# A change to a kernel

A Trainium2 kernel in raw Bass. Each change is traced through the code before it is run; then its result is given, and at the end why.

## The inputs

From the reference program:

~~~python
kernel_name = 'mk_flamingo_gated_d4_seqx_r4_7c7bfb'
~~~

The reference program's inputs, by name, type and shape:

~~~text
x: float32 [4, 512, 256]
ctx_1024: float32 [4, 1024, 256]
mask_BxSxS2_bf1: bool [4, 512, 1024]
g_xattn: float32 [4]
g_ffn: float32 [4]
L0_xattn_wq: float32 [256, 256]
L0_xattn_bq: float32 [256]
L0_xattn_wk: float32 [256, 256]
L0_xattn_bk: float32 [256]
L0_xattn_wv: float32 [256, 256]
L0_xattn_bv: float32 [256]
L0_xattn_wo: float32 [256, 256]
L0_xattn_bo: float32 [256]
L0_ffn_w1: float32 [1024, 256]
L0_ffn_b1: float32 [1024]
L0_ffn_w2: float32 [256, 1024]
L0_ffn_b2: float32 [256]
L1_xattn_Wq: float32 [16, 256, 16]
L1_xattn_bq: float32 [16, 16]
L1_xattn_Wk: float32 [16, 256, 16]
L1_xattn_bk: float32 [16, 16]
L1_xattn_Wv: float32 [16, 256, 16]
L1_xattn_bv: float32 [16, 16]
L1_xattn_Wo: float32 [256, 256]
L1_xattn_bo: float32 [256]
L1_ffn_kernel: bfloat16 [256, 256]
L1_ffn_input_scale: float32 [1]
L1_ffn_kernel_scale: float32 [1]
L1_ffn_bias: bfloat16 [256]
L2_xattn_W: float32 [256, 256]
L2_xattn_b: float32 [256]
L2_ffn_W_r: float32 [256, 256]
L2_ffn_W_k: float32 [256, 256]
L2_ffn_W_v: float32 [256, 256]
L2_ffn_mu_r: float32 [256]
L2_ffn_mu_k: float32 [256]
L3_xattn_Wq: float32 [256, 256]
L3_xattn_bq: float32 [256]
L3_xattn_Wk: float32 [256, 256]
L3_xattn_bk: float32 [256]
L3_xattn_Wv: float32 [256, 256]
L3_xattn_bv: float32 [256]
L3_xattn_Wo: float32 [256, 256]
L3_xattn_bo: float32 [256]
L3_ffn_Wqkv: float32 [6, 256, 3072]
L3_ffn_q_scale: float32 [6, 64]
L3_ffn_k_scale: float32 [6, 64]
L3_ffn_Wo: float32 [6, 1024, 256]
L3_ffn_ln_g: float32 [6, 256]
L3_ffn_ln_b: float32 [6, 256]
L3_ffn_W1: float32 [6, 256, 1364]
L3_ffn_b1: float32 [6, 1364]
L3_ffn_W2: float32 [6, 682, 256]
L3_ffn_b2: float32 [6, 256]
~~~

## The kernel

This version passes the check below. Parts that the changes do not touch are left out, as marked.

~~~python
from contextlib import ExitStack
import numpy as np
import concourse.bass as bass
from concourse import mybir
ALU = mybir.AluOpType
ACT = mybir.ActivationFunctionType
AX = mybir.AxisListType
F32 = mybir.dt.float32
F32R = mybir.dt.float32r
BF16 = mybir.dt.bfloat16
FP8 = mybir.dt.float8e4
U8 = mybir.dt.uint8
I32 = mybir.dt.int32
P = 128
B, S, S2, D = 4, 512, 1024, 256
C = D // P
H = 16
HD = D // H
QT = S // P
# ... lines 20 to 29 left out
DEPTH, LHD, WIN = 6, 64, 64
INNER = H * LHD
HID = int(D * 4 * 2 / 3)
HT = -(-HID // P)
# ... lines 34 to 50 left out
        self.parts, self.count, self.nth, self.place, self.now = list(parts), {}, {}, {}, 0
        for i, (stage, u) in enumerate(self.parts):
# ... lines 53 to 57 left out
        for self.now, (stage, u) in enumerate(self.parts):
# ... lines 59 to 74 left out
class Waiting:
    def __init__(self, engine):
        self.engine, self.met = engine, {}
    def wait_ge(self, sem, value):
        if self.met.get(sem.name, 0) < value:
            self.engine.wait_ge(sem, value)
            self.met[sem.name] = value
# ... lines 82 to 90 left out
UNITS = [(L, b) for L in (0, 1, 3) for b in range(B)]
# ... lines 92 to 94 left out
def first_order():
    turn = {}
    def put(t, *parts):
        turn.setdefault(t, []).extend(parts)
# ... lines 99 to 126 left out
        for t, stage in zip(at, ("ln0", "ln1", "ls", "ln2", "ln3")):
# ... lines 128 to 133 left out
    def heads_out(t0, u, at):
        for m, (first, last) in enumerate(at):
            put(t0 + first, ("wp", u + (m,)))
            put(t0 + last, ("wo", u + (m,)))
            put(t0 + last + 1, ("wr", u + (m,)))
# ... lines 139 to 150 left out
        for c, at in enumerate(((7, 8, 9, 10, 11), (9, 11, 12, 13, 14))):
# ... lines 152 to 193 left out
    for n, u in enumerate(UNITS):
        t0 = 64 * n
# ... lines 196 to 205 left out
        if n:
            heads_out(t0, UNITS[n - 1], ((31, 32), (34, 35)) if among else ((28, 30), (31, 32)))
        put(t0 + 63, *({4: [("wl", "L1_o")], 8: [("wl", "L3_o")]}.get(n, [])))
    for j, x in enumerate(signs):
        put(j * 62 // 30, *x)
    for b in range(B):
        steps(64 * (6 + b), "s2p", [(b, qt) for qt in range(QT)], range(31, 51, 5))
    put(64 * 5 + 40, ("wl", "L2_ff"), ("wl", "L2_att"))
# ... lines 214 to 220 stand in the diff
    put(end + 40, ("kp", 3))
    for b, t in ((0, end - 30), (1, end - 24)):
        put(t, ("nx", b))
    put(end + 2, ("nw", 0), ("nw", 1))
    put(end + 5, ("nr", 0), ("nw", 2))
    gelu_turns = {t for t in turn for p in turn[t] if p[0] == "gl"}
    def place(t):
        late = 3 if t - 1 in gelu_turns else 0
        return sorted(turn[t], key=lambda p: {"E": late, "M": 1}.get(p[0], 2) if t >= 0 else 2)
    busy = {"PV", "pj", "va", "wp", "wo", "f0a", "f0p", "f0b", "m1", "ep", "s2p", "s2", "t2", "v2p", "v2", "k2", "r2", "r3"}
    order = Order(p for t in sorted(turn) for p in place(t))
    order.halved = [p[1] for t in sorted(turn) for p in place(t) if p[0] == "E" and not busy & {q[0] for q in turn[t]}]
    return order
def first_part(nc, a, at, s):
    tensor, vector, scalar, gpsimd, sync = nc.tensor, nc.vector, nc.scalar, nc.gpsimd, nc.sync
    PE, V, A, G, SP = at.PE, at.V, at.A, at.G, at.SP
    X, gates, vec, sm, psum, tokens = at.X, at.gates, at.vec, at.sm, at.psum, at.tokens
    ident, ident_b, ones_mean = at.ident, at.ident_b, at.ones_mean
    order = first_order()
    S_ = {name: s(name) for name in (
        "ln0_pool ln1_pe ln1_dve gl_act f0a_dve fr_pool ln1_act ln1_pool ln2_pe ln2_dve ln2_pool ln3_pe ln3_dve pj_pe pj_f pj_act pj_pool pk_act pk_pool va_pe va_dve mc_act M_pe M_dve Eh_act sha_dve "
        "sh_pe sh_dve E_pe E_act PV_pe T_act R_dve T_pool wo_pe wo_act wr_pool bA_act bP_pe bP_act bS_act bS_pool "
        "f0a_pe f0b_pe f0b_act qw_dve qa_act qd_dve q1_pool m1_pe m1_act m1_dve ep_pe ep_act s2_pe s2_dve s2_act s3_dve s4_act t2_pe t2_act "
        "v2_pe v2_dve mw_act mx_dve k2_pe k2_relu k2_act r2_pe r2_dve r2_act r3_pe r3_dve r3_pool cp_dve "
        "att_in wo_in ff_in l2_in kept cx_in cx2_in ctok_in").split()}
    at.kept = S_["kept"]
# ... lines 247 to 254 left out
    with ExitStack() as p1:
# ... lines 256 to 336 left out
        one = plan(order, (6, 7),
                   lambda p: whole(p) + ([("acc", p[1][:3])] if p[0] == "PV" and p[1][3] == 0 else []),
                   lambda p: leaves(p, CLOSES) + ([(("acc", p[1]), "T_act")] if p[0] == "T" else []))
# ... lines 340 to 343 left out
        def bank(key):
            return psum[:, one[key][0], :]
        def pair(key):
            return psum[:, two[key][0]:two[key][0] + 2, :]
        def buf(key):
            return work[:, works[key][0], :]
        def left(got, key, waits):
            before = got[key][1]
            if before:
                waits.wait_ge(S_[before[0]], before[1])
# ... lines 354 to 359 left out
        at_ = order.at
# ... lines 361 to 374 left out
        def ctx_tokens(n, of=cx):
            return [of[:, c, n * S:(n + 1) * S] for c in range(C)]
        def tensor_program():
            for stage, u in order.walk():
                if stage == "ln1":
                    PE.wait_ge(S_["ln0_pool"], at_("ln0", u))
                    left(one, ("ln1", u), PE)
                    tensor.matmul(bank(("ln1", u)), ones_mean[:, :], buf(("ln", u, 0)), start=True, stop=True).then_inc(S_["ln1_pe"], 1)
# ... lines 383 to 534 left out
                elif stage == "t2":
                    PE.wait_ge(S_["s4_act"], at_("s3", u))
                    for kt in range(KT):
                        part = slice(kt % 4 * P, (kt % 4 + 1) * P)
# ... lines 539 to 598 left out
        def vector_program():
# ... lines 600 to 602 left out
            for stage, u in order.walk():
# ... lines 604 to 613 left out
                elif stage == "ln2":
                    V.wait_ge(S_["ln2_pe"], at_("ln2", u))
                    vector.tensor_scalar(ln_stats[:, 0, :], bank(("ln2", u))[:, 0:QT], EPS, None, ALU.add).then_inc(S_["ln2_dve"], 1)
# ... lines 617 to 621 left out
                elif stage == "va":
                    L, b, k2 = u
                    n = unit_of[L, b]
                    if n:
                        V.wait_ge(S_["PV_pe"], at_("PV", UNITS[n - 1] + (3, 2 * k2 + 1)))
# ... lines 627 to 648 left out
                elif stage == "sha":
# ... lines 650 to 657 left out
                    vector.tensor_tensor(mx[:, 0:16], mx[:, 0:16], mx[:, 32:48], ALU.add).then_inc(S_["sha_dve"], 1)
# ... lines 659 to 682 left out
                elif stage == "f0a":
# ... lines 684 to 687 left out
                    vector.tensor_scalar(hidden[:, i, :], bank(("f0a", u)), vec("L0_b1", i), None, ALU.add).then_inc(S_["f0a_dve"], 1)
                elif stage == "qw":
                    if u == 0:
                        V.wait_ge(S_["ff_in"], 48)
                        V.wait_ge(S_["f0b_pe"], 2 * B)
# ... lines 693 to 719 left out
                elif stage == "q1":
                    step.join()
                    vector.tensor_tensor(big, big, lo8, ALU.add).then_inc(S_["qd_dve"], 1)
                elif stage == "m2":
                    b, m = u
                    V.wait_ge(S_["m1_act"], at_("m1", u))
                    vector.scalar_tensor_tensor(out=tokens(b, m), in0=yq[:, S:2 * S], scalar=gates[:, 5:6], in1=tokens(b, m),
                                                op0=ALU.mult, op1=ALU.add).then_inc(S_["m1_dve"], 1)
# ... lines 728 to 754 left out
                elif stage == "r2":
                    V.wait_ge(S_["r2_pe"], at_("r2", u))
                    left(works, ("sg", u), V)
                    vector.tensor_scalar(buf(("sg", u)), bank(("r2", u)), -80.0, None, ALU.max).then_inc(S_["r2_dve"], 1)
# ... lines 759 to 773 left out
                elif stage == "nr":
                    V.wait_ge(early["rt_in"], 16 + 32)
# ... lines 776 to 788 left out
        def scalar_program():
            for stage, u in order.walk():
# ... lines 791 to 811 left out
                elif stage == "pc":
# ... lines 813 to 816 left out
                    scalar.activation(parts[:, i % 3, 0, :], buf(("f", u)), ACT.Copy).then_inc(S_["pj_act"], 1)
                elif stage == "pk":
                    i = at_("pj", u) - 1
                    A.wait_ge(S_["pj_pool"], at_("pc", u))
                    scalar.activation(parts[:, i % 3, 1, :], buf(("f", u)), ACT.Copy).then_inc(S_["pk_act"], 1)
# ... lines 822 to 874 left out
                elif stage == "T":
# ... lines 876 to 878 left out
                    if n > 3:
                        A.wait_ge(S_["wo_pe"], at_("wo", UNITS[n // 4 - 1] + (1,)))
# ... lines 881 to 909 left out
                elif stage == "ep":
                    b, m, n = u
                    A.wait_ge(S_["ep_pe"], at_("ep", u))
                    A.wait_ge(S_["f0b_pe"], 2 * B)
# ... lines 914 to 917 left out
                elif stage == "sx":
                    b, qt = u
                    A.wait_ge(S_["s2_dve"], at_("s2", u))
                    if qt:
                        A.wait_ge(S_["t2_pe"], at_("t2", (b, qt - 1)))
# ... lines 923 to 928 left out
                elif stage == "tc":
                    b, qt = u
                    A.wait_ge(S_["t2_pe"], at_("t2", u))
# ... lines 932 to 946 left out
        def added_left(waits):
            i = order.now
            for st, u in reversed(order.parts[:i]):
                if st in ("wo", "f0b"):
                    done, sem = {"wo": ("wr", "wr_pool"), "f0b": ("fr", "fr_pool")}[st]
                    waits.wait_ge(S_[sem], at_(done, u))
                    break
        def gpsimd_program():
            pool_step = at.pool_step
            for stage, u in order.walk():
                if stage == "ln0":
                    L, b = u
                    if x_after(L, b):
                        sem, st, w = x_after(L, b)
                        G.wait_ge(S_[sem], at_(st, w))
                    elif b:
                        G.wait_ge(at.x_in, 16 * C * B)
                    else:
                        G.wait_ge(at.x_in, 16 * C)
                    left(works, ("ln", u, 0), G)
                    gpsimd.tensor_tensor(buf(("ln", u, 0)), tokens(b, 0), tokens(b, 1), ALU.add).then_inc(S_["ln0_pool"], 1)
                elif stage == "ls":
                    G.wait_ge(S_["ln1_act"], at_("ls", u))
                    sq = [buf(("ln", u, c)) for c in range(C)]
                    gpsimd.tensor_tensor(sq[0], sq[0], sq[1], ALU.add).then_inc(S_["ln1_pool"], 1)
                elif stage == "bS":
# ... lines 973 to 976 left out
                    G.wait_ge(S_["bP_act"], at_("bP", k))
                    G.wait_ge(S_["bS_act"], at_("bS", u))
# ... lines 979 to 982 left out
                    gpsimd.tensor_tensor(w, w, sg, ALU.add).then_inc(S_["bS_pool"], 1)
                elif stage == "ln2":
                    G.wait_ge(S_["ln2_dve"], at_("ln2", u))
                    gpsimd.tensor_tensor(ln_stats[:, 1, :], ln_stats[:, 0, :], minus_half, ALU.pow).then_inc(S_["ln2_pool"], 1)
                elif stage == "pc":
                    i = at_("pj", u) - 1
                    f = buf(("f", u))
                    G.wait_ge(S_["pj_act"], at_("pc", u))
                    gpsimd.tensor_tensor(f, f, parts[:, i % 3, 0, :], ALU.subtract).then_inc(S_["pj_pool"], 1)
                elif stage == "pk":
                    i = at_("pj", u) - 1
                    G.wait_ge(S_["pk_act"], at_("pk", u))
                    gpsimd.tensor_tensor(parts[:, i % 3, 2, :], buf(("f", u)), parts[:, i % 3, 1, :],
                                         ALU.subtract).then_inc(S_["pk_pool"], 1)
                elif stage == "nx":
                    G.wait_ge(early["xs_act"], at_("nx", u))
# ... lines 999 to 1001 left out
                elif stage == "nw":
                    these = slice(u * STAGED, (u + 1) * STAGED)
                    G.wait_ge(early["lq_dve"], at_("nw", u))
                    gpsimd.tensor_tensor(nxt.w_lo[:, 0, these], nxt.staged[:, u % 2, :], nxt.w_hi[:, 0, these].bitcast(F32),
                                         ALU.subtract).then_inc(early["lq_pool"], 1)
                elif stage == "wr":
                    L, b, m = u
                    G.wait_ge(S_["wo_act"], at_("wo", u))
                    gpsimd.tensor_tensor(tokens(b, m), tokens(b, m), added[:, :], ALU.add).then_inc(S_["wr_pool"], 1)
                elif stage == "fr":
                    b, m = u
                    G.wait_ge(S_["f0b_act"], at_("f0b", u))
                    gpsimd.tensor_tensor(tokens(b, m), tokens(b, m), added[:, :], ALU.add).then_inc(S_["fr_pool"], 1)
                elif stage == "q1":
                    big, aux = qwork[1], spare[u[1]]
                    G.wait_ge(S_["qd_dve"], at_("q1", u))
                    pool_step(gpsimd.tensor_tensor(aux, aux, aux, ALU.subtract))
                    pool_step.join()
                    gpsimd.tensor_tensor(xq[:, u[1], :], big, aux, ALU.add).then_inc(S_["q1_pool"], 1)
                elif stage == "r3":
                    b, m = u
                    G.wait_ge(S_["r3_dve"], at_("r3", u))
                    gpsimd.tensor_tensor(tokens(b, m), tokens(b, m), buf(("sg", u)), ALU.add).then_inc(S_["r3_pool"], 1)
                elif stage == "R" and u[3] == QT - 1:
                    L, b, g, i = u
                    n = group_of[L, b, g]
                    G.wait_ge(S_["R_dve"], n + 1)
                    gpsimd.tensor_tensor(outs[:, g, :], outs[:, g, :], sums[:, :], ALU.mult).then_inc(S_["T_pool"], 1)
        def sync_program():
            for stage, u in order.walk():
                if stage == "wl":
                    if u in ("L0_att", "L1_att", "L3_att"):
                        L = int(u[1])
                        if L:
                            done = (0, 3) if L == 1 else (1, 3)
                            SP.wait_ge(S_["pj_pe"], at_("pj", done + (5,)))
                            SP.wait_ge(S_["va_pe"], at_("va", done + (3,)))
                            SP.wait_ge(S_["va_dve"], at_("va", done + (3,)))
                        sync.dma_start(w_att[:, 0:6 * D], a[u][:, 0:6 * D]).then_inc(S_["att_in"], 16)
                        sync.dma_start(w_att[:, 6 * D:7 * D], a["bv"][:, (0, 1, None, 2)[L], :]).then_inc(S_["att_in"], 16)
                    elif u in ("L0_o", "L1_o", "L3_o"):
                        L = int(u[1])
                        if L:
                            SP.wait_ge(S_["wo_pe"], at_("wo", (0 if L == 1 else 1, 3, 1)))
# ... lines 1046 to 1050 left out
                    elif u == "L2_ff":
                        SP.wait_ge(S_["f0b_pe"], 2 * B)
# ... lines 1053 to 1059 left out
                elif stage == "cx":
                    b, n = u[1], unit_of[u]
                    if n:
                        SP.wait_ge(S_["va_pe"], at_("va", UNITS[n - 1] + (3,)))
                    for c in range(C):
                        sync.dma_start(cx[:, c, :], a["ctxT"][c * P:(c + 1) * P, b, :]).then_inc(S_["cx_in"], 16)
                elif stage == "pk":
# ... lines 1067 to 1070 left out
                    SP.wait_ge(S_["pk_pool"], at_("pk", u))
                    sync.dma_start(dram[m * P:(m + 1) * P, :, n * S:(n + 1) * S], parts[:, i % 3, :, :]).then_inc(parts_out[i % 3], 16)
                elif stage == "st":
                    L, b, g = u
                    n = group_of[u]
                    for j in range(3 * (g // 2), 3 * (g // 2) + 3):
                        i = at_("pj", (L, b, j)) - 1
                        SP.wait_ge(parts_out[i % 3], 16 * (i // 3 + 1))
                    if n > 2:
                        SP.wait_ge(S_["E_pe"], at_("E", GROUPS[n - 3] + (KT - 1, 1)))
# ... lines 1081 to 1088 left out
                elif stage == "sh":
                    n = group_of[u]
                    SP.wait_ge(S_["sh_dve"], at_("sh", u))
# ... lines 1092 to 1094 left out
                elif stage == "ml":
                    b, i = u
                    j = at_("ml", u) - 1
                    if j > 1:
                        SP.wait_ge(S_["mc_act"], j - 1)
# ... lines 1100 to 1105 left out
                elif stage == "xl":
                    b = u
                    if b:
                        SP.wait_ge(S_["v2_pe"], at_("v2", (b - 1, QT - 1)))
                    SP.wait_ge(S_["q1_pool"], at_("q1", (b, 1)))
                    SP.wait_ge(S_["m1_dve"], at_("m2", (b, 1)))
                    for c in range(C):
                        sync.dma_start(cx2[:, c, :], a["ctxT"][c * P:(c + 1) * P, b, :]).then_inc(S_["cx2_in"], 16)
                elif stage == "xt":
                    b = u
                    if b:
                        SP.wait_ge(S_["v2_pe"], at_("v2", (b - 1, QT - 1)))
                    SP.wait_ge(S_["q1_pool"], at_("q1", (b, 1)))
                    sync.dma_start(ctok, a["ctx"][b].rearrange("(t p) n -> p t n", p=P)).then_inc(S_["ctok_in"], 16)
                elif stage == "nw":
                    for sem, n in arena_free:
                        SP.wait_ge(S_[sem], n)
                    if u > 1:
                        SP.wait_ge(early["lq_pool"], u - 1)
                    sync.dma_start(nxt.staged[:, u % 2, :], a["quads"][0, 0][:, u * STAGED:(u + 1) * STAGED]).then_inc(at.staged_in[u % 2], 16)
                elif stage == "nr":
                    for sem, n in masks_free:
                        SP.wait_ge(S_[sem], n)
                    sync.dma_start(nxt.band[:, :, :, :], a["band"]).then_inc(early["rt_in"], 16)
                    sync.dma_start(nxt.rotary[:, 0], a["rotary"]).then_inc(early["rt_in"], 16)
                    sync.dma_start(nxt.scales[:, :, :], a["qk_scale"][0]).then_inc(early["rt_in"], 16)
                elif stage == "kp":
                    b = u
                    SP.wait_ge(S_["wr_pool"], at_("wr", (3, b, 1)))
                    if b:
                        SP.wait_ge(S_["kept"], 16 * C * b)
                    for c in range(C):
                        sync.dma_start(at.x_kept[c * P:(c + 1) * P, b, :], tokens(b, c)).then_inc(S_["kept"], 16)
        tensor_program()
        vector_program()
        scalar_program()
# ... lines 1142 to 1147 stand in the diff
QW = C * 3 * 4 * LHD
FW = C * 2 * HT * P + HT * D
COLS = 3 * 4 * LHD
STAGED = 512
HALF = LHD // 2
MOVES = 2
def weights_of(d, g, b):
# ... lines 1155 to 1160 stand in the diff
        turn.setdefault(t, []).extend(parts)
    def load(t, step, name, chunks):
        for n, j in enumerate(chunks):
            put(t + n * step, ("lq", name + (j,)))
    halves = [((0, 0), (1, 0), (1, 1), (0, 1), (2, 0), (3, 0), (3, 1), (2, 1)), ((2, 2), (3, 2), (3, 3), (2, 3), (0, 2), (1, 2), (1, 3), (0, 3))]
    units = [(d, g, b) for d in range(DEPTH) for half in halves for g, b in half]
    for d in range(DEPTH):
        t0 = 64 * d
# ... lines 1169 to 1177 left out
        for stage, lag in (("qkv", 0), ("mv", 1), ("rot", 1), ("tr", 3), ("sc", 4), ("ex", 4), ("dv", 5), ("pt", 6), ("pv", 7)):
# ... lines 1179 to 1183 left out
    for d in range(DEPTH):
        for b in range(B):
# ... lines 1186 to 1188 left out
            if d == DEPTH - 1 and b == B - 2:
                gates, linear, second = (40, 42, 44), (41, 43, 45), (46, 47, 48)
            elif d == DEPTH - 1 and b == B - 1:
                norm, gates, linear, second = (40, 41, 42, 43, 44, 46, 46), (47, 49, 51), (48, 50, 52), (53, 54, 55)
            for t, stage in zip(norm, ("fo", "fa", "fq", "fb", "fy", "fc", "fd")):
                put(t0 + t, (stage, (d, b)))
            for j in range(HT // 2):
# ... lines 1196 to 1206 stand in the diff
    def place(t, p):
        if t < 0:
            return 40 if p[0] not in rank else rank[p[0]]
        return rank.get(p[0], 20)
    return Order(p for t in sorted(turn) for p in sorted(turn[t], key=lambda p: place(t, p)))
def last_part(nc, a, at, s):
    tensor, vector, scalar, gpsimd, sync = nc.tensor, nc.vector, nc.scalar, nc.gpsimd, nc.sync
    PE, V, A, G, SP = at.PE, at.V, at.A, at.G, at.SP
    vec, sm, psum, tokens = at.vec, at.sm, at.psum, at.tokens
    ident, ident_b, ones_mean = at.ident, at.ident_b, at.ones_mean
    order = last_order()
    S_ = dict(at.early)
# ... lines 1219 to 1225 left out
    with ExitStack() as p2:
# ... lines 1227 to 1251 left out
        def half_tiles(stage, u):
            j = u[2]
            if stage == "hg":
                return [("gate", u[:2], 2 * j), ("gate", u[:2], 2 * j + 1) if j < HT // 2 - 1 else ("lin", u[:2], HT - 1)]
            return [("lin", u[:2], i) for i in (2 * j, 2 * j + 1) if i < HT - 1]
        def tiles_of(u):
            return 2 * u[2], 2 * u[2] + 1
        def batch_nth(u):
            return B * u[0] + u[1]
        def tile_nth(u, i):
            return HT * batch_nth(u) + i + 1
        def banks_taken(p):
            stage, u = p
# ... lines 1265 to 1271 stand in the diff
        def banks_left(p):
            stage, u = p
            if stage == "hg":
                return [(key, "hg_act") for key in half_tiles(stage, u) if key[0] == "gate"]
            if stage == "hm":
                return [(("lin", u[:2], i), ("hm_dve", tile_nth(u, i))) for i in tiles_of(u)]
            if stage == "fx":
                return [(("fw", u[:2], u[2]), "fx_dve")]
            if stage == "wx":
                return [(("wo", u), "add_dve")]
            return [(p + (i,), sem) for i, sem in enumerate(LEAVES.get(stage, ()))]
        one = plan(order, (2, 3, 4, 5, 6, 7), banks_taken, banks_left)
        two = plan(order, (0,), lambda p: [p[1]] if p[0] == "sc" else [], lambda p: [(p[1], "ex_act")] if p[0] == "ex" else [])
        def use(slots, opens, closes):
            return plan(order, range(slots),
                        lambda p: [(k, p[1][:n]) for st, n, end, ks in opens if p[0] == st and p[1][n:] in end for k in ks],
                        lambda p: [((k, p[1][:n]), sem(p[1]) if callable(sem) else sem)
                                   for st, n, end, ks, sem in closes if p[0] == st and p[1][n:] in end for k in ks])
# ... lines 1290 to 1298 left out
        val_at = use(7, [("qkv", 4, any_, ["v"])], [("pv", 4, any_, ["v"], "pv_pe")])
        mix_at = plan(order, range(8),
                      lambda p: [p[1][:3] + (tt,) for tt in range(QT) if tt == p[1][3] + 1 or tt == p[1][3] == 0] if p[0] == "qkv" else [],
                      lambda p: [(p[1], "pv_pe")] if p[0] == "pv" else [])
        qry_at = use(1, [("tr", 4, any_, ["q"])], [("sc", 4, any_, ["q"], "sc_pe")])
        prob_at = use(3, [("ex", 4, any_, ["p"])], [("pt", 4, any_, ["p"], "pt_pe")])
        turn_at = use(2, [("pt", 4, any_, ["t"])], [("pv", 4, any_, ["t"], "pv_pe")])
        def work_opens(p):
# ... lines 1307 to 1313 stand in the diff
                return [(("g", u[:2], i), remainder(u, i)) for i in tiles_of(u)]
            names = {"rot": (("sq", "rot_dve"), ("t2", "rot_pool")), "tr": (("t1", "tr_pe"),), "fb": (("n0", "fb_pe"), ("n1", "fb_pe")),
                     "fd": (("c0", "fc_dve"), ("c1", "fc_dve")), "fy": (("c0", "fy_dve"), ("c1", "fy_dve")) if stage == "fy" and u[0] < 0 else ()}
            return [((k, u), sem) for k, sem in names.get(stage, ())]
        work_at = plan(order, range(9), work_opens, work_closes)
        stat_at = use(6, [("qkv", 4, any_, ["norm"])], [("ex", 4, any_, ["norm"], "ex_act")])
        soft_at = use(4, [("sc", 4, any_, ["soft"])], [("dv", 4, any_, ["soft"], "dv_dve")])
        stage_at = plan(order, range(2), lambda p: [p] if p[0] == "lq" else [], lambda p: [(p, "lq_pool")] if p[0] == "lq" else [])
        at_ = order.at
# ... lines 1323 to 1328 left out
        def left(got, key, waits):
            before = got[key][1]
            if before:
                waits.wait_ge(S_[before[0]], before[1])
# ... lines 1333 to 1335 left out
        def bank(key):
            return psum[:, one[key][0], :]
        def buf(*key):
            return work[:, work_at[key][0], :]
# ... lines 1340 to 1353 left out
        def three(ps, wh, wl, xh, xl, first, last, moving_weights=False):
# ... lines 1355 to 1358 left out
        def shift(d, c):
            return c if d >= 0 else 0
        def rows(i):
            return min(P, HID - i * P)
        def tok(tt):
            return slice(tt * P, (tt + 1) * P)
# ... lines 1365 to 1370 left out
        def soft(u):
            return small_stats[:, soft_at["soft", u][0], :]
        def window_keys(n, e, pair, w):
            even, odd = (w // 2, 4 + w // 2) if w % 2 == 0 else (w // 2, 5 + w // 2)
            part = keys[64 * e:64 * e + 64, n, pair, even * WIN:(even + 1) * WIN]
# ... lines 1376 to 1383 stand in the diff
                    w = weights_of(d, g, b)
                    PE.wait_ge(S_["lq_pool"], loaded(("q",) + w, 2))
                    PE.wait_ge(S_["xs_pool"], at_("xs", (d, b)))
                    qk, vp, wh, wl = bank(("qkv", u, 0)), bank(("qkv", u, 1)), wqkv_hi[:, wqkv_at[w][0], :], wqkv_lo[:, wqkv_at[w][0], :]
                    for i, (to, lo, hi, sem) in enumerate(((qk, 0, 512, "qk_pe"), (vp[:, 0:256], 512, COLS, "qkv_pe"))):
                        left(one, ("qkv", u, i), PE)
                        for c in range(C):
                            for n, (x_, w_) in enumerate(((xs_hi, wh), (xs_hi, wl), (xs_lo, wh))):
                                ins = tensor.matmul(to, x_[:, c, b % 2, tok(tt)], w_[:, c * COLS + lo:c * COLS + hi],
                                                    start=c == 0 and n == 0, stop=c == C - 1 and n == 2)
                        ins.then_inc(S_[sem], 1)
                elif stage == "tr":
                    PE.wait_ge(S_["rot_pool"], at_("rot", u))
                    left(one, ("tr", u, 0), PE)
                    t1 = buf("t1", u)
                    for j in range(4):
                        ins = tensor.transpose(bank(("tr", u, 0))[:, tok(j)], t1[:, tok(j)], ident[:, :])
# ... lines 1401 to 1406 stand in the diff
                    for w in range(2):
                        for e in range(2):
                            half = slice(64 * e, 64 * e + 64)
                            tensor.matmul(psum[64 * w:64 * w + 64, b0 + e, 0:2 * P], ident_b[half, half],
                                          bc(band[half, 1 if tt else 0, w, :], 1, 2), start=True, stop=False)
                    for pair in range(2):
                        for w in range(2):
                            for e in range(2):
                                ins = tensor.matmul(psum[64 * w:64 * w + 64, b0 + e, tok(pair)],
# ... lines 1416 to 1437 left out
                elif stage == "wo":
# ... lines 1439 to 1443 left out
                    left(one, ("wo", u), PE)
                    these = slice(2 * half * P, 2 * (half + 1) * P)
                    for m in range(C):
                        for k in range(2):
                            w0 = k * D + m * P
# ... lines 1449 to 1460 stand in the diff
                    ins.then_inc(S_["fb_pe"], 1)
                elif stage == "fy":
                    PE.wait_ge(S_["fb_pool"], at_("fb", u))
                    left(one, ("fy", u, 0), PE)
                    for tt in range(QT):
                        y = ln_stats[:, 1, tt:tt + 1]
                        row = bass.AP(y.tensor, y.offset, [list(y.ap[0]), [0, P]])
                        ins = tensor.transpose(bank(("fy", u, 0))[:, tok(tt)], row, ident[:, :])
                    ins.then_inc(S_["fy_pe"], 1)
                elif stage in ("hg", "ha"):
                    d, b, j = u
                    PE.wait_ge(S_["lq_pool"], loaded(("f", d), j, j + HT // 2))
                    PE.wait_ge(S_["fc_dve"], at_("fd", (d, b)))
                    for key in half_tiles(stage, u):
                        kind, _, i = key
                        left(one, key, PE)
                        for c in range(C):
                            w0 = c * 2 * HT * P + (2 * i + (kind == "gate")) * P
                            ins = three(bank(key), w12_hi[:, w0:w0 + P], w12_lo[:, w0:w0 + P], xn_hi[:, c, :], xn_lo[:, c, :], c == 0, c == C - 1)
                    ins.then_inc(S_[stage + "_pe"], 1)
# ... lines 1481 to 1487 stand in the diff
                            left(one, ("fw", (d, b), m), PE)
                        sem, n = remainder(u, i)
                        PE.wait_ge(S_[sem], n)
                        if i < HT - 1:
# ... lines 1492 to 1496 left out
        def vector_program():
            vector.memset(keys[:, :, :, 4 * WIN:5 * WIN], 0.0)
            vector.memset(mixed[:, :, :, :], 0.0)
            vector.memset(hid_hi[:, HT - 1, :].bitcast(F32), 0.0).then_inc(S_["zeroed"], 1)
            for stage, u in begun():
                if stage == "lq":
# ... lines 1503 to 1507 left out
                    elif u[1]:
                        last = (u[1] - 1, B - 1)
                        if u[-1] < 6:
                            V.wait_ge(S_["ha_pe"], at_("ha", last + (u[-1] % (HT // 2),)))
                        else:
                            at_("fw", last + (2,))
                            V.wait_ge(S_["fw_pe"], C * (batch_nth(last) + 1))
                    V.wait_ge(staged_in[slot], 16 * turn)
                    vector.tensor_copy(chunk(u)[1][0], staged[:, slot, :]).then_inc(S_["lq_dve"], 1)
                elif stage == "rt":
                    V.wait_ge(S_["rt_in"], 16 + 32 * at_("rt", u))
                    table = rotary[:, u % 2]
                    vector.tensor_tensor(table[:, 0], table[:, 0], bc(scales[:, :, :], 1, QT), ALU.mult)
                    for lo, of in ((0, HALF), (HALF, 0)):
                        part = table[:, 1, :, :, lo:lo + HALF]
                        ins = vector.tensor_tensor(part, part, bc(scales[:, :, of:of + HALF], 1, QT), ALU.mult)
                    ins.then_inc(S_["rt_dve"], 1)
                elif stage == "qkv":
                    d, g, b, tt = u
                    qk, t1, t2 = bank(("qkv", u, 0)), buf("t1", u), buf("t2", u)
                    V.wait_ge(S_["rt_dve"], at_("rt", d))
                    V.wait_ge(S_["qk_pe"], at_("qkv", u))
# ... lines 1530 to 1535 left out
                elif stage == "rot":
                    ss = stat("norm", u)[:, 0:8]
                    V.wait_ge(S_["sq_act"], at_("qkv", u))
                    left(stat_at, ("norm", u), V)
                    vector.tensor_reduce(ss, v8(buf("sq", u)), AX.X, ALU.add).then_inc(S_["rot_dve"], 1)
# ... lines 1541 to 1557 left out
                elif stage == "pv":
                    d, g, b, tt = u
# ... lines 1560 to 1562 left out
                elif stage == "wx":
# ... lines 1564 to 1567 left out
                    vector.tensor_tensor(x, wide(bank(("wo", u))), x, ALU.add).then_inc(S_["add_dve"], 1)
                elif stage == "fa":
                    d, b = u
                    V.wait_ge(S_["fa_pe"], at_("fa", u))
                    for c in range(C):
                        left(work_at, (f"c{c}", u), V)
                        ins = vector.tensor_tensor(buf(f"c{c}", u), tokens(b, c, shift(d, c)), bank(("fa", u, 0)), ALU.subtract)
                    ins.then_inc(S_["fa_dve"], 1)
                elif stage == "fb":
                    V.wait_ge(S_["fb_pe"], at_("fb", u))
                    vector.tensor_scalar(ln_stats[:, 0, :], bank(("fb", u, 0))[:, 0:QT], EPS, None, ALU.add).then_inc(S_["fb_dve"], 1)
                elif stage == "fy":
                    V.wait_ge(S_["fy_pe"], at_("fy", u))
                    if u[0] < 0:
                        V.wait_ge(at.kept, 16 * C * B)
                        for c in range(C):
                            ins = vector.tensor_tensor(tokens(u[1], c), buf(f"c{c}", u), bank(("fy", u, 0)), ALU.mult)
                    for c in range(C if u[0] >= 0 else 0):
                        xc = buf(f"c{c}", u)
                        ins = vector.scalar_tensor_tensor(out=xc, in0=xc, scalar=vec(f"ln_g{u[0]}", c), in1=bank(("fy", u, 0)),
                                                          op0=ALU.mult, op1=ALU.mult)
# ... lines 1589 to 1596 left out
                elif stage == "hm":
# ... lines 1598 to 1601 left out
                    for i in tiles_of(u):
                        r = rows(i)
                        vector.scalar_tensor_tensor(out=gated(i), in0=bank(("lin", (d, b), i))[0:r, :], scalar=vec(f"b1a{d}", i)[0:r, :],
                                                    in1=gated(i), op0=ALU.add, op1=ALU.mult).then_inc(S_["hm_dve"], 1)
                    if batch_nth(u):
                        V.wait_ge(S_["fw_pe"], C * batch_nth(u))
# ... lines 1608 to 1615 left out
                elif stage == "fx":
                    d, b, m = u
                    V.wait_ge(S_["fw_pe"], C * batch_nth(u) + m + 1)
                    vector.scalar_tensor_tensor(out=tokens(b, m), in0=bank(("fw", (d, b), m)), scalar=vec(f"b2{d}", m),
                                                in1=tokens(b, m), op0=ALU.add, op1=ALU.add).then_inc(S_["fx_dve"], 1)
                elif stage == "fin":
                    V.wait_ge(at.kept, 16 * C * (B + at_("kb", u)))
                    V.wait_ge(S_["fx_dve"], at_("fx", (DEPTH - 1, u, C - 1)))
                    for c in range(C):
                        vector.scalar_tensor_tensor(out=back[:, c, :], in0=tokens(u, c), scalar=at.gates[:, 7:8], in1=back[:, c, :],
                                                    op0=ALU.mult, op1=ALU.add).then_inc(S_["fin_dve"], 1)
        def scalar_program():
            for stage, u in begun():
                if stage == "xs":
                    d, b = u
                    if d:
                        A.wait_ge(S_["fx_dve"], at_("fx", (d - 1, b, C - 1)))
                    elif b == B - 1:
                        A.wait_ge(S_["fy_dve"], at_("fy", (-1, b)))
                    if d or b > 1:
                        A.wait_ge(S_["qkv_pe"], at_("qkv", (d, last_group(b - 2), b - 2, QT - 1) if b > 1 else (d - 1, last_group(b + 2), b + 2, QT - 1)))
# ... lines 1637 to 1639 left out
                elif stage == "qkv":
                    d, g, b, tt = u
                    A.wait_ge(S_["qkv_pe"], at_("qkv", u))
                    left(val_at, ("v", u), A)
                    heads = lambda ap: ap.rearrange("p (h d) -> p h d", h=4)
                    scalar.activation(vals[:, val_at["v", u][0], :, 0:LHD], heads(bank(("qkv", u, 1))[:, 0:256]), ACT.Copy).then_inc(S_["qkv_act"], 1)
                    A.wait_ge(S_["qkv_dve"], at_("qkv", u))
                    left(work_at, ("sq", u), A)
                    scalar.activation(buf("sq", u), bank(("qkv", u, 0)), ACT.Square).then_inc(S_["sq_act"], 1)
                elif stage == "tr":
                    tt, n, ps = u[3], key_at["kT", u[:3]][0], bank(("tr", u, 0))
# ... lines 1651 to 1655 left out
                    for pair in range(2):
                        part = keys[:, n, pair, tt * WIN:(tt + 1) * WIN]
# ... lines 1658 to 1674 left out
                elif stage == "pv":
                    d, g, b, tt = u
                    A.wait_ge(S_["pv_pe"], at_("pv", u))
                    if tt % 2 == 0 and (d, g, b) != (0, 0, 0):
                        A.wait_ge(S_["add_pe"], order.nth["wo", u[:3] + (tt // 2,)] - 2)
                    scalar.activation(att_hi[:, :, tok(tt)], wide(bank(("pv", u, 0))[:, 0:2 * P]), ACT.Copy).then_inc(S_["pv_act"], 1)
# ... lines 1681 to 1686 stand in the diff
                elif stage == "fc":
                    d, b = u
                    A.wait_ge(S_["fy_dve"], at_("fy", u))
                    if batch_nth(u):
                        A.wait_ge(S_["ha_pe"], HT // 2 * batch_nth(u))
                    for c in range(C):
                        ins = scalar.activation(xn_hi[:, c, :], buf(f"c{c}", u), ACT.Identity, bias=vec(f"ln_b{d}", c))
# ... lines 1694 to 1702 left out
        def gpsimd_program():
            pool_step = at.pool_step
            G.wait_ge(S_["zeroed"], 1)
            for stage, u in begun():
                if stage == "xs":
                    d, b = u
                    G.wait_ge(S_["xs_act"], at_("xs", u))
# ... lines 1710 to 1712 left out
                elif stage == "lq":
                    hi, lo = chunk(u)[1]
                    G.wait_ge(S_["lq_dve"], at_("lq", u))
                    gpsimd.tensor_tensor(lo, staged[:, stage_at["lq", u][0], :], hi.bitcast(F32), ALU.subtract).then_inc(S_["lq_pool"], 1)
                elif stage == "rot":
                    t1, t2, st = buf("t1", u), buf("t2", u), stat("norm", u)
                    G.wait_ge(S_["qkv_dve"], at_("qkv", u))
                    gpsimd.tensor_tensor(t1, t1, t2, ALU.add)
                    G.wait_ge(S_["rot_dve"], at_("rot", u))
                    pool_step(gpsimd.tensor_scalar(st[:, 0:8], st[:, 0:8], 1e-24, None, ALU.max))
                    pool_step.join()
                    pool_step(gpsimd.tensor_tensor(st[:, 8:16], st[:, 0:8], minus_half[:, :], ALU.pow))
                    pool_step.join()
                    k = t1[:, 4 * LHD:8 * LHD].rearrange("p (h d) -> p h d", h=4)
# ... lines 1727 to 1737 stand in the diff
                    G.wait_ge(S_["fb_dve"], at_("fb", u))
                    gpsimd.tensor_tensor(ln_stats[:, 1, :], ln_stats[:, 0, :], minus_half[:, 0:QT], ALU.pow).then_inc(S_["fb_pool"], 1)
                elif stage == "hm":
                    d, b, j = u
                    for i in tiles_of(u):
                        if i < HT - 1:
                            G.wait_ge(S_["hi_dve"], tile_nth(u, i))
                            gpsimd.tensor_tensor(hid_lo[:, i, :], buf("g", (d, b), i), hid_hi[:, i, :].bitcast(F32), ALU.subtract).then_inc(S_["hm_pool"], 1)
        def sync_program():
            for stage, u in begun():
                if stage == "mv":
                    n, tt = at_("mv", u), u[3]
                    came = mixed_in[(n - 1) % MOVES]
                    SP.wait_ge(S_["qkv_act"], at_("qkv", u))
                    if n > MOVES:
                        SP.wait_ge(came, moved(n - MOVES))
                    from_ = vals[:, val_at["v", u][0], :, 0:LHD]
                    if tt < QT - 1:
                        nxt = u[:3] + (tt + 1,)
                        left(mix_at, nxt, SP)
# ... lines 1758 to 1764 left out
                elif stage == "rt":
                    if u:
                        SP.wait_ge(S_["rt_dve"], u)
                    if u > 1:
                        SP.wait_ge(S_["qkv_dve"], at_("qkv", (u - 2, 0, B - 1, QT - 1)))
                    sync.dma_start(rotary[:, u % 2], a["rotary"]).then_inc(S_["rt_in"], 16)
                    sync.dma_start(scales[:, :, :], a["qk_scale"][u]).then_inc(S_["rt_in"], 16)
                elif stage == "kb":
                    if u:
                        SP.wait_ge(S_["written"], 16 * C * at_("fin", u - 1))
                    else:
                        SP.wait_ge(S_["qkv_dve"], at_("qkv", (DEPTH - 2, 0, B - 1, QT - 1)))
                    for c in range(C):
                        sync.dma_start(back[:, c, :], at.x_kept[c * P:(c + 1) * P, u, :]).then_inc(at.kept, 16)
                elif stage == "fin":
                    for c in range(C):
                        SP.wait_ge(S_["fin_dve"], C * (at_("fin", u) - 1) + c + 1)
                        sync.dma_start(at.out[c * P:(c + 1) * P, u, :], back[:, c, :]).then_inc(S_["written"], 16)
            SP.wait_ge(S_["written"], 16 * C * B)
# ... lines 1784 to 1802 left out
def build(nc, a, out):
    ctx = ExitStack()
    with ctx:
# ... lines 1806 to 1810 left out
        at = Shared()
        at.PE, at.V, at.A, at.G, at.SP = (Waiting(e) for e in (tensor, vector, scalar, gpsimd, sync))
        PE, V, A, G, SP = at.PE, at.V, at.A, at.G, at.SP
        at.vector_step, at.pool_step = s("vector_step"), Steps(at.G, s("pool_step"))
        psum = ctx.enter_context(nc.psum_tensor("psum", [P, 8, 512], F32))
        at.early = {name: s(name) for name in ("xs_act", "xs_pool", "lq_dve", "lq_pool", "rt_in", "rt_dve")}
        at.staged_in = [s(f"staged_in{i}") for i in range(2)]
        X = sb("x_resid", [P, C, B, ROW])
        vecs = sb("vecs", [P, N_VECS])
        gates = sb("gates", [P, 8])
        ones_mean = sb("ones_mean", [P, P])
# ... lines 1822 to 1837 left out
        def tokens(b, c, shift=0):
            return X[:, c, b, PAD - shift:ROW - shift]
# ... lines 1840 to 1858 left out
        at.bias_f = new("bias_f", C)
# ... lines 1860 to 1867 left out
        at.X, at.gates, at.vec, at.sm, at.psum, at.tokens, at.step = X, gates, vec, sm, psum, tokens, step
        at.ident, at.ident_b, at.ones_mean, at.minus_half, at.x_in, at.x_kept, at.out = ident, ident_b, ones_mean, minus_half, x_in, x_kept, out
        at.next = Early(nc)
# ... lines 1871 to 1916 left out
    for name, at in VECS.items():
# ... lines 1918 to 1964 left out
~~~

## The check

Each version is built for the chip and then run in the instruction-level simulator with its race detector on. The run must end, and the outputs must be finite and agree with the reference within bounds. A version can fail by a data race, a semaphore race, a deadlock, NaN or inf, wrong values, a read of memory that it has not written, or a refusal by the build. The simulator fills memory that was never written with NaN and refuses most reads of bytes that still belong to an earlier tile.

## Change 1, to the kernel above

~~~diff
--- before.py
+++ after.py
@@ -214,7 +214,7 @@
     for i in range(4):
         put(64 * 5 + 50 + i, ("qw", i))
     end = 64 * 12
-    heads_out(end, UNITS[-1], ((29, 29), (31, 31)))
+    heads_out(end, UNITS[-1], ((29, 30), (29, 31)))
     for b, t in ((0, end - 124), (1, end - 64)):
         last_norm(b, [t + x for x in (0, 2, 4, 5, 8, 10, 12)])
     last_norm(2, [end - 20 + x for x in range(7)])
@@ -1142,6 +1142,7 @@
         gpsimd_program()
         sync_program()
         last = (UNITS[-1] + (C - 1,))
+        at.residual = S_["wr_pool"], order.nth["wr", last]
         PE.wait_ge(S_["wo_act"], order.nth["wo", last])
         for w in (V, A, G, SP):
             w.wait_ge(S_["wr_pool"], order.nth["wr", last])
@@ -1155,6 +1156,12 @@
     return d, 1 if b >= B // 2 and g < 2 else 0, g
 def last_group(b):
     return 3 - b
+def second_matrix(d, b, part):
+    if (d, b) == (DEPTH - 1, B - 1):
+        return [[(0, i) for i in range(4)], [(1, i) for i in range(4)], [(m, i) for m in range(C) for i in (4, 5)]][part]
+    return [(m, i) for m in range(C) for i in range(HT)][4 * part:4 * part + 4]
+def done_by(d, b, part):
+    return [m for m in range(C) if (m, HT - 1) in second_matrix(d, b, part)]
 def last_order():
     turn = {}
     def put(t, *parts):
@@ -1196,11 +1203,11 @@
                 put(t0 + gates[j], ("hg", (d, b, j)))
                 put(t0 + linear[j], ("ha", (d, b, j)), ("hm", (d, b, j)))
             for i, t in enumerate(second):
-                put(t0 + t, ("fw", (d, b, i)), *([("fx", (d, b, i - 1))] if i else []))
+                put(t0 + t, ("fw", (d, b, i)), *([("fx", (d, b, j)) for j in done_by(d, b, i)]))
             if d == DEPTH - 1:
                 put(t0 + second[0], ("kb", b))
                 put(t0 + second[2] + 1, ("fin", b))
-    for t, stage in zip((8, 9, 10, 11, 12), ("fo", "fa", "fq", "fb", "fy")):
+    for t, stage in zip((8, 9, 10, 12), ("fa", "fq", "fb", "fy")):
         put(t, (stage, (-1, B - 1)))
     rank = {st: i for i, st in enumerate(("mv", "sc", "pv", "tr", "fc", "rot", "dv", "ex", "pt", "wx", "fo"))}
     rank.update({"qkv": 30, "wo": 31, "lq": 32})
@@ -1265,7 +1272,7 @@
             if stage in ("hg", "ha"):
                 return half_tiles(stage, u)
             if stage == "fw":
-                return [("fw", u[:2], m) for m in range(C) if m == u[2]]
+                return [("fw", u[:2], m) for m in range(C) if (m, 0) in second_matrix(*u)]
             if stage == "wo":
                 return [("wo", u)]
             return [p + (i,) for i in range(ONE.get(stage, 0))]
@@ -1307,7 +1314,7 @@
             stage, u = p
             if stage == "hg":
                 return [("g", u[:2], i) for i in tiles_of(u)]
-            return [(k, u) for k in {"qkv": ("sq", "t1", "t2"), "fo": ("n0",), "fa": ("c0", "c1"), "fq": ("n1",)}.get(stage, ())]
+            return [(k, u) for k in {"qkv": ("sq", "t1", "t2"), "fo": ("n0",), "fa": ("c0", "c1"), "fq": ("n0", "n1") if stage == "fq" and u[0] < 0 else ("n1",)}.get(stage, ())]
         def work_closes(p):
             stage, u = p
             if stage == "hm":
@@ -1376,8 +1383,6 @@
             dims = [list(d) for d in part.ap]
             return bass.AP(part.tensor, part.offset, [dims[0], [(odd - even) * WIN, 2], [1, WIN]])
         def tensor_program():
-            PE.wait_ge(S_["rt_in"], 16 + 32)
-            PE.wait_ge(S_["zeroed"], 1)
             for stage, u in begun():
                 if stage == "qkv":
                     d, g, b, tt = u
@@ -1401,6 +1406,8 @@
                     ins.then_inc(S_["tr_pe"], 1)
                 elif stage == "sc":
                     tt = u[3]
+                    PE.wait_ge(S_["rt_in"], 16 + 32)
+                    PE.wait_ge(S_["zeroed"], 1)
                     PE.wait_ge(S_["tr_act"], at_("tr", u))
                     left(two, u, PE)
                     b0, n, q = two[u][0], key_at["kT", u[:3]][0], queries[:, qry_at["q", u][0], :, :]
@@ -1449,12 +1456,26 @@
                             ins = three(bank(("wo", u))[:, 2 * m * P:2 * (m + 1) * P], wh[:, w0:w0 + P], wl[:, w0:w0 + P],
                                         att_hi[:, k, these], att_lo[:, k, these], k == 0, k == 1)
                     ins.then_inc(S_["add_pe"], 1)
+                elif stage == "fa" and u[0] < 0:
+                    PE.wait_ge(*at.residual)
+                    left(one, ("fa", u, 0), PE)
+                    for c in range(C):
+                        ins = tensor.matmul(bank(("fa", u, 0)), ones_mean[:, :], tokens(u[1], c), start=c == 0, stop=c == C - 1)
+                    ins.then_inc(S_["fa_pe"], 1)
+                elif stage == "fb" and u[0] < 0:
+                    PE.wait_ge(S_["fa_act"], at_("fq", u))
+                    left(one, ("fb", u, 0), PE)
+                    for tt in range(QT):
+                        for c in range(C):
+                            ins = tensor.matmul(bank(("fb", u, 0))[:, tt:tt + 1], buf(f"n{c}", u)[:, tok(tt)], ones_mean[:, 0:1],
+                                                start=c == 0, stop=c == C - 1)
+                    ins.then_inc(S_["fb_pe"], 1)
                 elif stage == "fa":
                     PE.wait_ge(S_["fo_pool"], at_("fo", u))
                     left(one, ("fa", u, 0), PE)
                     tensor.matmul(bank(("fa", u, 0)), ones_mean[:, :], buf("n0", u), start=True, stop=True).then_inc(S_["fa_pe"], 1)
                 elif stage == "fb":
-                    PE.wait_ge(S_["fa_pool"], at_("fa", u))
+                    PE.wait_ge(S_["fa_pool"], batch_nth(u) + 1)
                     left(one, ("fb", u, 0), PE)
                     for tt in range(QT):
                         ins = tensor.matmul(bank(("fb", u, 0))[:, tt:tt + 1], buf("n0", u)[:, tok(tt)], ones_mean[:, 0:1], start=True, stop=True)
@@ -1481,7 +1502,7 @@
                 elif stage == "fw":
                     d, b, part = u
                     PE.wait_ge(S_["lq_pool"], loaded(("f", d), HT, HT + 1 + (part > 0)))
-                    for m, i in [(m, i) for m in range(C) for i in range(HT)][4 * part:4 * part + 4]:
+                    for m, i in second_matrix(d, b, part):
                         to = bank(("fw", (d, b), m))
                         w0 = C * 2 * HT * P + i * D + m * P
                         if i == 0:
@@ -1681,6 +1702,8 @@
                 elif stage == "fq":
                     A.wait_ge(S_["fa_dve"], at_("fa", u))
                     left(work_at, ("n1", u), A)
+                    if u[0] < 0:
+                        left(work_at, ("n0", u), A)
                     for c in range(C):
                         ins = scalar.activation(buf(f"n{c}", u), buf(f"c{c}", u), ACT.Square)
                     ins.then_inc(S_["fa_act"], 1)
@@ -1727,11 +1750,10 @@
                     gpsimd.tensor_tensor(k, k, bc(st[:, 12:16], 2, LHD), ALU.mult).then_inc(S_["rot_pool"], 1)
                 elif stage == "fo":
                     d, b = u
-                    if d >= 0:
-                        G.wait_ge(S_["add_dve"], at_("wx", (d, last_group(b), b, 1)))
+                    G.wait_ge(S_["add_dve"], at_("wx", (d, last_group(b), b, 1)))
                     left(work_at, ("n0", u), G)
-                    gpsimd.tensor_tensor(buf("n0", u), tokens(b, 0, 0), tokens(b, 1, shift(d, 1)), ALU.add).then_inc(S_["fo_pool"], 1)
-                elif stage == "fq":
+                    gpsimd.tensor_tensor(buf("n0", u), tokens(b, 0, 0), tokens(b, 1, 1), ALU.add).then_inc(S_["fo_pool"], 1)
+                elif stage == "fq" and u[0] >= 0:
                     G.wait_ge(S_["fa_act"], at_("fa", u))
                     gpsimd.tensor_tensor(buf("n0", u), buf("n0", u), buf("n1", u), ALU.add).then_inc(S_["fa_pool"], 1)
                 elif stage == "fb":
~~~

### Trace

1. Hunks in the diff's order.
   - `heads_out(end, ...)`: the last unit's `wp`/`wo`/`wr` times; banks 6 and 7, `added`, `wr_pool`.
   - `at.residual`: carries `wr_pool` and a count into the last part.
   - `second_matrix`, `done_by`: (m, i) lists for `fw`, and m lists for `fx`.
   - `fw`/`fx` placement; the (-1, 3) norm loses `fo` and its `fb` moves from 11 to 10.
   - `banks_taken` for `fw`; `work_opens` for `fq` (`n0` added when d < 0).
   - The PE waits on `rt_in` and `zeroed` move from the program's head into `sc`.
   - New PE branches `fa` and `fb` for d < 0; `fa_pool` is waited to `batch_nth(u) + 1`.
   - PE `fw` loop; scalar `fq` takes `n0`; gpsimd `fo` and `fq` serve d >= 0 only.

2. Head schedule. With `end` as zero, the new times are m=0: wp 29, wo 30, wr 31; m=1: wp 29, wo 31, wr 32. Before, m=0 had 29, 29, 30. Can `added` be overwritten early? `added_left` at wo m=1 finds wo m=0 and waits `wr_pool` for wr m=0. At time 31 wr m=0 is put in loop trip m=0, ahead of wo m=1 in trip m=1, and the sort key is 2 for both, so the stable sort keeps wr first. The named count refers to something earlier in the order, so gpsimd is not waiting on a later wo. No cycle.

3. Banks for the heads: `plan(order, (6, 7), ...)` now has two output keys open together from 29 to 30, where each pair used to be sequential. Does a third key overlap? The accumulator of the last PV group closes at T. Since the old wo m=0 at 29 needed the last group's output, T stands no later than 29, and the loop over units puts its parts before this call. The last norm of batch 2 ends at end-14. Two banks suffice on the printed lines; the bodies of `wp` and `wo` are left out.

4. `at.residual`. `last` is (3, 3, 1) and `nth["wr", last]` is the last of 3*4*2 = 24 wr parts. Each increments `wr_pool` by 1, so the value is 24. V, A, G and SP already wait on the same pair. Does the semaphore live on? `at.kept = S_["kept"]` is used in the last part in the same way, so these semaphores outlive the first part.

5. Moved waits. The old head made PE wait `zeroed`, which V increments after its own wait on `wr_pool`. PE now starts the last part behind `PE.wait_ge(S_["wo_act"], order.nth["wo", last])`. Could PE write a bank that another engine still reads?
   - ScalarE: its PSUM reads up to the last wo precede that increment in its queue, which the Trainium skill's PSUM page calls strict FIFO.
   - VectorE: its last head work increments `R_dve`; G waits it before `T_pool`, and the wo results rest on those outputs. Its norm reads for batch 2 are earlier in its queue.
   - GpSimd has no PSUM access.
   No reader is left outside the chain.

6. What did `rt_in` and `zeroed` protect in SBUF? `band` and the zero columns of `keys` are read by `sc`, after the moved waits. `mixed` is read by `pv`, and `hid_hi` by `fw`, both after the first `sc` on PE. `qkv` waits `lq_pool` and `xs_pool`; `tr` waits `rot_pool` and reads `t1` and `ident`. Can the value 48 be met by other increments? The three `nr` DMAs give 48. The `rt` DMA for u=1 waits `rt_dve` >= 1, and V bumps that only after waiting 48. So 48 always means those three. `Waiting` emits the wait once; later trips are already met.

7. New `fa` for (-1, 3). PE waits `wr_pool` 24, then `left`, then two matmuls: `ones_mean` against `tokens(3, 0)` and `tokens(3, 1)`, start on c=0 and stop on c=1. `X` and `ones_mean` come from the same default `sb(...)`, so the dtypes agree. Shape [128, 512] fills one 2 KiB bank. Bytes: gpsimd's wr for m=0 and m=1 wrote them, before count 24. The later overwrite is V's `fy`, which waits `fy_pe`, behind these matmuls, and `kept` for the DMA that saves them. Ordered both ways.

8. New `fq` and `fb`. V writes `c0`, `c1` and increments `fa_dve`; A squares c0 into `n0` and c1 into `n1`, with `fa_act` on the second. PE waits `fa_act` at `at_("fq", u)` = 1. Who owns `n0`? `work_opens` opens both at `fq`, `left` is called for both, and `fb` closes both with `fb_pe`. No `fo` for d=-1 exists to open it twice. If the arena held first-part bytes, A has already waited `wr_pool`.
   Accumulation: for tt=0, c=0 start clears the bank's bits and writes column 0, then c=1 adds. For tt=1, the start clears bits again but not data, as the skill's PSUM page says, so column 0 keeps its finished sum; the same holds through tt=3. The interleaving is closed per column, never two groups open.

9. Counts after the removals. `fo_pool`: -1 is gone from the order and from gpsimd, so `at_("fo", u)` still matches. `fa_act`: both `fa` and `fq` keep the -1 entry, and A increments for it, so d >= 0 counts match. `fa_pool`: no increment for -1, so (0, 0) waits 1, (0, 1) waits 2, (5, 3) waits 24; 24 increments exist. This needs batches in order, as the `fc` wait on `ha_pe` also counts them. `fb_pool`, `fb_dve` and `fy_dve` are unchanged. `tokens(b, 1, 1)` equals `shift(d, 1)` for d >= 0.

10. `fw`. HID = 682, HT = 6. Ordinary batches: part 0 = m0 i0-3; part 1 = m0 i4-5, m1 i0-1; part 2 = m1 i2-5, as before. `done_by` gives [], [0], [1], matching the old `fx` i-1. Banks open at part 0 for m0 and part 1 for m1, as before.
    Last batch: part 0 = m0 i0-3; part 1 = m1 i0-3; part 2 = (0,4), (0,5), (1,4), (1,5). `done_by` = [], [], [0, 1]. Weight chunks: w2 begins at column 3072, chunk 6, two i per chunk; part 0 needs 6 and 7, the same span as before, and later parts wait for 8. Both accumulations stay open at once, but in separate banks, so no start clears the other's bits.

11. Does `fw_pe` still count? Its increment is in lines left out. Two increments over three parts mean it hangs on a tile's end, not on a part's end; m0 ends before m1, so `fx` waits 2*23+1 = 47 and 48 in order. All `hm` parts stand at 48 to 52, before `fw` at 53. `fin` at 56 follows both `fx`, and its `at_("fx", ...)` lies behind it.

12. Weighing. No step leaves a fault. The riskiest new access is PE's early start on PSUM without the `zeroed` wait; the line that closes it is `PE.wait_ge(S_["wo_act"], order.nth["wo", last])` with V's work upstream. Next is PE's read of `tokens(3, c)`, closed by `PE.wait_ge(*at.residual)`. What remains is the unseen bank plan of the heads and the unseen `fw_pe` line. The forecast is that the version passes.

Verdict before the run: it passes the check (chance of passing: 85 in 100).

### Result

The version failed with a data race.

~~~text
RaceCondition: Single-core race (core 0)
WRITE(mixed_vals) without proper synchronization with prior op WRITE(mixed_vals) which is DVE instruction #1938, but this WRITE is only synchronized with DVE instructions through #1936. The current op is SDMA packets on HWDGE queue of SP (qSPDynamicHW) engines 0,1,2,3,4,5,6,7,8,9,10,11,12,13,14,15 (#899 on engine 0).
Prior Instruction I-42322 : DVE Memset out=[dt.float32@mixed_vals_set:[[2048, 128], [1, 2048]]] mode=Const constant=0 
Current Instruction I-63503 :  SP DMACopy wait:S[qkv_act]>=1 out=[dt.float32@mixed_vals_set+131328:[[2048, 64], [1, 256]]] in=[dt.float32@vals_set+114688:[[1792, 64], [1, 256]]] queue=qSPDynamicHW mode=Copy oob_is_err=True cce_op=AluOpType.bypass single_packet=False ant_dge_precooked=False  update:S[mixed_in0]+=16
~~~

## Why change 1 failed

Another version passed the same check. Against the failing version:

~~~diff
--- before.py
+++ after.py
@@ -1766,6 +1766,7 @@
                             G.wait_ge(S_["hi_dve"], tile_nth(u, i))
                             gpsimd.tensor_tensor(hid_lo[:, i, :], buf("g", (d, b), i), hid_hi[:, i, :].bitcast(F32), ALU.subtract).then_inc(S_["hm_pool"], 1)
         def sync_program():
+            SP.wait_ge(S_["zeroed"], 1)
             for stage, u in begun():
                 if stage == "mv":
                     n, tt = at_("mv", u), u[3]
~~~

The memset of `mixed` and the first `mv` DMA into it are no longer ordered. VectorE runs `vector.memset(mixed[:, :, :, :], 0.0)` and increments `zeroed` on the memset after it.

In the kernel before the change, PE opened with `PE.wait_ge(S_["zeroed"], 1)`. Every `qkv` matmul, the `qkv_act` that follows `qkv_pe`, and the DMA behind `SP.wait_ge(S_["qkv_act"], ...)` therefore came after the memsets. The change puts that wait in `sc`, placed at lag 4, while `qkv` is at lag 0 and `mv` at lag 1.

ScalarE increments `qkv_act` before `A.wait_ge(S_["qkv_dve"], ...)`, so VectorE's `qkv` work does not intervene. GpSimd's own `zeroed` wait seems not to help, because the first `xs` parts and weight chunks, whose `xs_pool` and `lq_pool` the first `qkv` waits for, are made early as `nx` and `nw` (likely; the `nx` increment and `begun` are left out). The message agrees: the DMA waits only `qkv_act`>=1 and knows VectorE through #1936, but the memset is #1938.

The rule comes from the message and the skill's overview: engines order only through semaphores.

`SP.wait_ge(S_["zeroed"], 1)` ahead of the SP loop restores the order and cures it. On a chip a late memset could zero values the DMA had delivered; no chip was run.

The trace in hindsight. Step 6 failed. It asked what the waits protected and answered "`mixed` is read by `pv`, and `hid_hi` by `fw`, both after the first `sc` on PE". Only PE's reads were considered. That the wait also carried order to other engines was not checked for SBUF.

The printed code points to a writer of `mixed`: stage `mv` takes `came = mixed_in[(n - 1) % MOVES]`, sets `from_` to a slice of `vals` and calls `left(mix_at, nxt, SP)`; the DMA itself is in lines left out, and the message shows it writing `mixed_vals`. Its wait is `qkv_act`, which stands on `qkv_pe`; the lag list puts `mv` three places before `sc`. Tracing `zeroed` from that DMA backwards finds no wait, once the early `nx` and `nw` work is taken into account.

Step 5 followed readers of PSUM left over from the first part, and step 12 ranked that as the main risk of the moved wait, so the SP queue went unvisited. The recounted numbers of steps 4, 9 and 10 (24 `wr` parts, 24 `fa_pool` increments, `HT` of 6, column 3072) hold.

To carry over. When a wait moves later on one engine, list every access on other engines and DMA queues that reached the awaited write through that engine's increments, writers included, and find another wait for each one that now comes before the new place.
